# A change to a kernel

A Trainium2 kernel in raw Bass. Each change is traced through the code before it is run; then its result is given, and at the end why.

## The inputs

The reference program's inputs, by name, type and shape:

~~~text
L0_attn_x: float32 [32, 256, 128]
L0_attn_W_in: float32 [128, 512]
L0_attn_W_delta: float32 [256, 256]
L0_attn_b_delta: float32 [256]
L0_attn_W_B: float32 [256, 16]
L0_attn_W_C: float32 [256, 16]
L0_attn_A_log: float32 [256, 16]
L0_attn_D_param: float32 [256]
L0_attn_W_out: float32 [256, 128]
L0_ffn_Wg: float32 [8, 128]
L0_ffn_routing_bias: float32 [8]
L0_ffn_W1: float32 [8, 341, 128]
L0_ffn_W2: float32 [8, 341, 128]
L0_ffn_W3: float32 [8, 128, 341]
L0_ffn_Ws1: float32 [341, 128]
L0_ffn_Ws2: float32 [341, 128]
L0_ffn_Ws3: float32 [128, 341]
~~~

## The kernel

This version passes the check below. Parts that the changes do not touch are left out, as marked.

~~~python
import concourse.bass as bass
from concourse import mybir
from contextlib import ExitStack
F32 = mybir.dt.float32
F32R = mybir.dt.float32r
ALU = mybir.AluOpType
ACT = mybir.ActivationFunctionType
AX = mybir.AxisListType
P = 128
SEQ = 256
TOK = 512
TT = TOK // P
DI = 256
NH = DI // P
NS = 16
GN = 2
NG = NS // GN
NU = NG * NH
E = 8
NX = E + 1
TOPK = 4
HID = 341
NK = 24
HIDDEN = NK * P
EPS = 1e-5
GROUP = 3
GROUP_TILES = 8
GROUPS = NX // GROUP
GROUP_HID = GROUP * HID
def group_pieces():
    pieces = []
    for e in range(GROUP):
        for k in range(HID * e // P, -(-HID * (e + 1) // P)):
            pieces.append((e, k, max(HID * e, P * k), min(HID * (e + 1), P * (k + 1))))
    return pieces
PIECES = group_pieces()
PAIRS = len(PIECES)
NPAIR = GROUPS * PAIRS
TILES = [[(GROUP_TILES * grp + k, PAIRS * grp + n) for n, (of, k, _, _) in enumerate(PIECES) if of == e]
         for grp in range(GROUPS) for e in range(GROUP)]
LAST_EXPERT = [max(e for e in range(NX) if k in dict(TILES[e])) for k in range(NK)]
DA_RING = 8
HB_RING = 4
BB_RING = 4
GATED_RING = 8
S_RING = 3
GATE_STEPS = 12
ABSENT = -3.0e38
CHOSEN = 3.0e38
TABLE_OF = {"soft": "natural_log_exp_and_others", "decay": "natural_log_exp_and_others",
            "gate_exp": "natural_log_exp_and_others", "wi": "silu_and_others", "wi_res": "silu_and_others",
            "silu": "silu_and_others"}
EV_STEPS = 1 + E * TT
W3_STEPS = NX * TT
SP_ORDER = """
c:bbc.3.4.5.6.7 c:load_cur.0 d:b_out.0 m:load_x.0 d:bbc.0.1.2 b:store.0
"""
PE_ORDER = """
b:w3.30 d:turn.0 b:w3.31 d:turn.1.2 b:w3.32 d:turn.3 c:x1T.0 b:w3.33.34.35 d:turn.4 c:h12.0 d:turn.5 c:h12.1
c:gate.0 c:h12.2.3 d:wi_res.0 c:w3.0.1.2.3 d:turn.6.7 c:h12.4.5 d:turn.8 c:h12.6 d:turn.9 c:h12.7 c:w3.4.5.6
d:turn.10 c:h12.8 d:turn.11 c:w3.7 c:h12.9 d:turn.12 c:h12.10 d:turn.13 c:h12.11 d:wi_res.1 c:h12.12 c:w3.8.9.10
d:turn.14.15 c:w3.11 c:h12.13 e:xT.0 d:turn.16 c:h12.14 d:turn.17.18 c:w3.12.13.14.15 e:wi.0 c:h12.15.16
d:turn.19 e:wi.1 d:turn.20 c:h12.17 d:turn.21.22 c:w3.16.17.18 d:turn.23 e:bt.0 c:w3.19 e:dz.0 c:h12.18 e:dz.1
d:turn.24 c:w3.20 d:turn.25 c:w3.21 c:h12.19 c:w3.22 d:turn.26.27 c:w3.23 c:h12.20 d:turn.28.29.30 c:h12.21
d:turn.31 c:h12.22 d:yT.0 c:w3.24 d:yT.1 c:w3.25 e:ct.0 c:w3.26.27 c:h12.23 d:wo.0 c:w3.28.29
"""
ACT_ORDER = """
c:gate_exp.0 d:decay.9 c:silu.3 d:ud.0 c:silu.4.5.6.7 d:ud.1 d:decay.10 d:wi_res.0 c:silu.8.9.10.11.12
d:wi_res.1 d:decay.11.12 c:silu.13.14 e:xT.0 e:wi.0 c:silu.15 e:wi.1 c:silu.16.17 d:decay.13.14.15 e:bt.0 m:xn.0
e:zb.0 c:silu.18 e:zb.1 e:soft.0 c:silu.19.20.21.22 e:decay.0.1.2 c:silu.23 e:decay.3.4.5 e:first.0.1 e:decay.6
d:x1n.0 e:decay.7 d:x1T.0 d:xh.0 d:silu.0.1.2 e:decay.8
"""
DVE_ORDER = """
d:scan.2.3 c:xl.0 d:sum.3.4 b:ev.8 d:sum.5 c:gated.0.1 c:gate.0 c:gated.2 d:scan.4.5 c:gated.3 d:sum.6 c:ev.0
c:gated.4 d:sum.7.8 c:gated.5.6 d:sum.9 c:ginv.0 d:scan.6 c:gated.7 d:scan.7 d:sum.10 c:gated.8 d:sum.11 c:ev.1
c:gated.9 d:sum.12 c:gated.10 d:sum.13 d:scan.8 c:gated.11 d:scan.9 c:gated.12 d:sum.14.15 c:ev.2 d:sum.16
c:gated.13.14 d:sum.17 d:scan.10.11 d:sum.18 c:gated.15 c:ev.3 d:sum.19.20.21.22 c:gated.16.17 d:scan.12
d:sum.23 c:ev.4 d:scan.13.14 d:sum.24.25 c:gated.18 d:scan.15 f:ln.0 d:sum.26.27.28 c:gated.19 d:sum.29
c:gated.20 d:sum.30.31 c:ev.5 d:z.0 c:gated.21 d:z.1 e:c.0 c:ev.6 c:gated.22 e:scan.0.1 d:x1.0 c:gated.23 c:ev.7
e:sum.2
"""
POOL_ORDER = """
c:dbu.11.12.13.14.15 d:delta.0 d:du.0 d:dbu.0.1.2 c:ymul.0 d:dbu.3 c:rstd1.0 d:dbu.4.5.6 c:gem.0 d:dbu.7
m:rstd.0 c:w.0 d:dbu.8.9.10
"""
def orders():
    steps = {}
    for engine, text in (("sp", SP_ORDER), ("pe", PE_ORDER), ("act", ACT_ORDER), ("dve", DVE_ORDER),
                         ("pool", POOL_ORDER)):
        steps[engine] = []
        for entry in text.split():
            part, step = entry.split(":")
            step, *args = step.split(".")
            steps[engine] += [(part, step, int(arg)) for arg in args]
    return steps
def mamba_moe_kernel(nc, x, w_in, w_delta, b_delta, w_b, w_c, a_log, d_param, w_out, wg_t, bias, w1_all,
                     w2_all, w3_all, sel_states, sel_experts, out):
    NT = x.shape[0] * x.shape[1] // TOK
    steps = orders()
    SIDE = ("xT", "wi", "wi_res", "dz", "bt", "ct", "yT", "wo", "x1T", "gate")
    SHIFT = {"f": 1, "m": 0, "e": -1, "d": -2, "c": -3, "b": -4}
    USED = {part for engine in steps for part, _, _ in steps[engine]}
    FIRST = -1
    LAST = NT - 1 - min(SHIFT[part] for part in USED)
    READS = {"xT": "xT", "wi": "wi", "wi_res": "wi_res", "zb": "dz", "bt": "bt", "c": "ct", "z": "yT", "x1": "wo",
             "x1T": "x1T", "gate": "gate"}
    FILLED_IN = {(step, arg): part for part, step, arg in steps["pe"] if step in SIDE}
    LATE = any(FILLED_IN[READS[step], arg] != part for engine in ("act", "dve")
               for part, step, arg in steps[engine] if step in READS)
    LOOP = (1 + LATE - min(SHIFT[part] for part in USED), NT - 1)
    def body_parts(j):
        return "".join(part for part, shift in SHIFT.items() if 0 <= j + shift < NT)
    ALL = body_parts(LOOP[0])
    def side_uses(parts):
        return [(p, s, a) for p, s, a in steps["pe"] if s in SIDE and p in parts]
    def side_before(j, looped=False):
        if looped:
            return side_before(LOOP[0]) - LOOP[0] * len(side_uses(ALL))
        return sum(len(side_uses(body_parts(i))) for i in range(FIRST, j))
    ctx = ExitStack()
    with ctx:
        def sb(name, shape, dt=F32):
            return ctx.enter_context(nc.sbuf_tensor(name, shape, dt))
        def bank(name):
            return ctx.enter_context(nc.psum_tensor(name, [P, 512], F32))
        def sem(name):
            return ctx.enter_context(nc.semaphore(name))
# ... lines 128 to 133 left out
        a_sb = sb("a_sb", [P, NH, NS])
# ... lines 135 to 138 left out
        w1h = sb("w1h", [P, HIDDEN], F32R)
        w1l = sb("w1l", [P, HIDDEN], F32R)
        w2h = sb("w2h", [P, HIDDEN], F32R)
        w2l = sb("w2l", [P, HIDDEN], F32R)
# ... lines 143 to 145 left out
        xn = sb("xn", [P, TT, P])
# ... lines 147 to 149 left out
        soft = sb("soft", [P, NH, TOK])
        delta = sb("delta", [P, NH, TOK])
        y = sb("y", [P, NH, TOK])
        du = sb("du", [P, NH, TOK])
        cbT = sb("cbT", [2 * NS, TOK])
        c_sb = sb("c_sb", [P, TT, NS])
        bbc = sb("bbc", [P, BB_RING, GN * TOK])
        decay = sb("decay", [P, DA_RING, GN, TOK])
        hb = sb("hb", [P, HB_RING, GN, TOK])
        acc = sb("acc", [P, TT, DI])
        one = sb("one", [P, 1])
        stats = {t: sb(f"stats_{t}", [P, TT, 6]) for t in ("x", "x1")}
        mv = {t: sb(f"mv_{t}", [P, TT, 2]) for t in ("x", "x1")}
        veps = {t: sb(f"veps_{t}", [P, TT]) for t in ("x", "x1")}
        negm = {t: sb(f"negm_{t}", [P, TT]) for t in ("x", "x1")}
        rstd = {t: sb(f"rstd_{t}", [P, TT]) for t in ("x", "x1")}
        shift = {t: sb(f"shift_{t}", [P, TT]) for t in ("x", "x1")}
        x1 = sb("x1", [P, TT, P])
        x1n = sb("x1n", [P, TT, P])
        x1nT = sb("x1nT", [P, TOK])
        xh = sb("xh", [P, TOK], F32R)
        xl = sb("xl", [P, TOK], F32R)
# ... lines 172 to 175 left out
        gem = sb("gem", [P, TT, E])
        gsum = sb("gsum", [P, TT])
        ginv = sb("ginv", [P, TT])
        w = sb("w", [P, TT, E])
        s = sb("s", [P, S_RING, TOK])
        gated = sb("gated", [P, GATED_RING, TOK])
        stage = gated[:, :, :].rearrange("p a t -> p (a t)")[:, 0:HIDDEN]
        stage_in = stage.rearrange("p (g c) -> p g c", g=GROUPS)[:, :, 0:GROUP_HID]
        stage_pad = stage.rearrange("p (g c) -> p g c", g=GROUPS)[:, :, GROUP_HID:]
        w3_by_group = w3_sb[:, :, :].rearrange("p (g n) d -> p g n d", g=GROUPS)
        o = sb("o", [P, TT, P])
        b_rows = nc.dram_tensor("b_rows", [NS * TOK], F32, kind="Internal").ap()
        h1_bank = [bank(f"h1_{i}") for i in range(2)]
        h2_bank = [bank(f"h2_{i}") for i in range(2)]
        eo_bank = bank("eo_bank")
        turn_bank = [bank(f"turn_{i}") for i in range(2)]
        side = bank("side")
        consts, blank = sem("consts"), sem("blank")
        small_in = sem("small_in")
        w1_in, w2_in, w3_in = sem("w1_in"), sem("w2_in"), sem("w3_in")
        a_exped, a_ready = sem("a_exped"), sem("a_ready")
        w_hi, w_lo = sem("w_hi"), sem("w_lo")
        x_in_sem, x_cur_sem, out_stored = sem("x_in_sem"), sem("x_cur_sem"), sem("out_stored")
        ln_steps = {"x": sem("ln_steps_x"), "x1": sem("ln_steps_x1")}
        rstd_steps = {"x": sem("rstd_steps_x"), "x1": sem("rstd_steps_x1")}
        xn_ready = {"x": sem("xn_ready_x"), "x1": sem("xn_ready_x1")}
        xnT_ready, wi_ready, sres_ready = sem("xnT_ready"), sem("wi_ready"), sem("sres_ready")
        side_full = sem("side_full")
        zb_ready, soft_steps, delta_ready, du_ready = (
            sem("zb_ready"), sem("soft_steps"), sem("delta_ready"), sem("du_ready"))
        cbT_ready, b_stored, c_ready = sem("cbT_ready"), sem("b_stored"), sem("c_ready")
        bbc_in = [sem(f"bbc_in_{r}") for r in range(BB_RING)]
        dbu_ready, decay_ready, scanned = sem("dbu_ready"), sem("decay_ready"), sem("scanned")
        turned, summed = sem("turned"), sem("summed")
        first_ready = sem("first_ready")
        ud_ready, z_ready, y_ready = sem("ud_ready"), sem("z_ready"), sem("y_ready")
        x1_ready, x1T_ready, xh_ready, xl_ready = sem("x1_ready"), sem("x1T_ready"), sem("xh_ready"), sem("xl_ready")
        gate_steps, gex_ready, gem_ready, ginv_steps, w_ready = (
            sem("gate_steps"), sem("gex_ready"), sem("gem_ready"), sem("ginv_steps"), sem("w_ready"))
        h1_full, h2_full, s_ready, gated_ready = sem("h1_full"), sem("h2_full"), sem("s_ready"), sem("gated_ready")
# ... lines 216 to 218 left out
        def count(turn, per, c):
            j, back = turn
            return per * j + (per * back + c)
        def wait_before(eng, s_, turn, per, c):
            value = count(turn, per, c)
            if isinstance(value, int):
                if value <= 0:
                    return
            else:
                assert per * (LOOP[0] + turn[1]) + c > 0
            eng.wait_ge(s_, value)
        def carry_waits(eng):
            eng.nop(nofuse=True)
        def bodies(eng, program):
            for j in range(FIRST, LOOP[0]):
                program(j, body_parts(j))
            with eng.Fori(*LOOP) as j:
                program(j, ALL)
            for j in range(LOOP[1], LAST + 1):
                program(j, body_parts(j))
        def turn_of(j, part):
            return (j, SHIFT[part])
        def side_index(j, parts, part, step, arg):
            filled = FILLED_IN[step, arg]
            late = SHIFT[filled] - SHIFT[part]
            if isinstance(j, int):
                return side_uses(body_parts(j - late)).index((filled, step, arg)) + 1 + side_before(j - late)
            uses = side_uses(ALL)
            return count((j, -late), len(uses), uses.index((filled, step, arg)) + 1 + side_before(0, True))
        def turned_before(grp):
            return 2 * GN * (grp - HB_RING // NH + 1)
        SMALL = 10
        CONSTS = 7
        FILLS = 2 * NS
        SUMS = 2 * FILLS - 4
        block = ctx.enter_context(nc.Block())
        @block.sync
        def _(sp_eng):
            def load_small():
# ... lines 258 to 265 left out
                for dst, src in small:
                    sp_eng.dma_start(dst, src).then_inc(small_in, 16)
                assert len(small) == SMALL
                sp_eng.wait_ge(blank, 2)
                sp_eng.dma_start(stage_in, w1_all.rearrange("p (g c) -> p g c", g=GROUPS)).then_inc(w1_in, 16)
                w3_of = w3_all.rearrange("(g c) d -> c g d", g=GROUPS)
                for n, (_, k, lo, hi) in enumerate(PIECES):
                    sp_eng.dma_start(w3_by_group[lo - k * P:hi - k * P, :, n, :], w3_of[lo:hi, :, :]).then_inc(w3_in, 16)
            def load_w2():
                sp_eng.wait_ge(w_lo, 1)
                sp_eng.dma_start(stage_in, w2_all.rearrange("p (g c) -> p g c", g=GROUPS)).then_inc(w2_in, 16)
            def program(j, parts):
                for part, step, arg in steps["sp"]:
# ... lines 279 to 300 left out
                    elif step == "bbc":
                        r = arg % BB_RING
                        if arg == 0:
                            sp_eng.wait_ge(b_stored, count(turn, 16, 16))
                            carry_waits(sp_eng)
                        wait_before(sp_eng, dbu_ready, turn, NU, NH * (arg - BB_RING) + NH)
                        carry_waits(sp_eng)
                        sp_eng.dma_start(bbc[:, r, :],
# ... lines 309 to 319 left out
        def _(pool):
            pool.memset(ident[:, :], 0.0).then_inc(consts, 1)
            pool.memset(g[:, :, E:], ABSENT).then_inc(consts, 1)
            pool.memset(needles[:, :, TOPK:], ABSENT).then_inc(consts, 1)
            pool.wait_ge(consts, 1)
            pool.affine_select(out=ident[:, :], in_=ident[:, :], compare_op=ALU.not_equal, fill=1.0, base=0,
                               pattern=[[-1, P]], channel_multiplier=1).then_inc(consts, 1)
            pool.memset(half_exp[:, :], -0.5).then_inc(consts, 1)
            pool.memset(one[:, :], 1.0).then_inc(consts, 1)
            pool.memset(decay[:, :, :, :].rearrange("p r n (b t) -> p (r n b) t", t=SEQ)[:, :, 0:1], 0.0).then_inc(consts, 1)
            pool.memset(stage_pad, 0.0).then_inc(blank, 1)
            pool.memset(w3_sb[:, :, :], 0.0).then_inc(blank, 1)
            pool.wait_ge(small_in, 16 * SMALL)
            def take_rstd(norm, turn):
                pool.wait_ge(ln_steps[norm], count(turn, 2 * TT, 2 * TT))
                wait_before(pool, xn_ready[norm], turn, TT, 0)
# ... lines 336 to 346 left out
            def program(j, parts):
                for part, step, arg in steps["pool"]:
# ... lines 349 to 355 left out
                    elif step == "delta":
                        pool.wait_ge(zb_ready, count(turn, NH, NH))
                        pool.wait_ge(soft_steps, count(turn, 4, 4))
                        pool.tensor_tensor(delta[:, :, :], delta[:, :, :], soft[:, :, :], ALU.add).then_inc(delta_ready, 1)
                    elif step == "du":
                        pool.wait_ge(delta_ready, count(turn, 1, 1))
                        pool.wait_ge(wi_ready, count(turn, NH, NH))
                        wait_before(pool, dbu_ready, turn, NU, 0)
                        pool.tensor_tensor(du[:, :, :], delta[:, :, :], u[:, :, :], ALU.mult).then_inc(du_ready, 1)
                    elif step == "dbu":
                        grp, h = divmod(arg, NH)
                        r = grp % BB_RING
                        pool.wait_ge(du_ready, count(turn, 1, 1))
                        pool.wait_ge(bbc_in[r], count(turn, 16 * NG // BB_RING, 16 * (grp // BB_RING + 1)))
                        wait_before(pool, turned, turn, FILLS, turned_before(grp))
                        pool.tensor_tensor(hb[:, arg % HB_RING, :, :],
                                           du[:, h, :].unsqueeze(1).broadcast_to((P, GN, TOK)),
                                           bbc[:, r, :].rearrange("p (n t) -> p n t", n=GN), ALU.mult).then_inc(dbu_ready, 1)
                    elif step == "ymul":
                        pool.wait_ge(z_ready, count(turn, NH, NH))
                        pool.wait_ge(sres_ready, count(turn, NH, NH))
                        pool.tensor_tensor(y[:, :, :], y[:, :, :], sres[:, :, :], ALU.mult).then_inc(y_ready, 1)
                    elif step == "gem":
                        pool.wait_ge(gex_ready, count(turn, 1, 1))
                        pool.wait_ge(gate_steps, count(turn, GATE_STEPS, GATE_STEPS))
                        wait_before(pool, w_ready, turn, 1, 0)
                        pool.tensor_tensor(gem[:, :, :], gm[:, :, :], mask[:, :, :], ALU.mult).then_inc(gem_ready, 1)
                    elif step == "w":
                        pool.wait_ge(ginv_steps, count(turn, 2, 2))
                        wait_before(pool, ev_done, turn, EV_STEPS, 0)
                        pool.tensor_tensor(w[:, :, :], gem[:, :, :],
                                           ginv[:, :].unsqueeze(2).broadcast_to((P, TT, E)), ALU.mult).then_inc(w_ready, 1)
            bodies(pool, program)
        @block.scalar
        def _(act):
            def read_side(j, parts, part, step, arg, out_ap, in_ap, func, ready):
                act.wait_ge(side_full, side_index(j, parts, part, step, arg))
                act.activation(out_ap, in_ap, func).then_inc(ready, 1)
            def normalize(norm, src, dst, turn):
                act.wait_ge(rstd_steps[norm], count(turn, 4, 4))
                for i in range(TT):
                    act.activation(dst[:, i, :], src[:, i, :], ACT.Identity, bias=shift[norm][:, i:i + 1],
                                   scale=rstd[norm][:, i:i + 1]).then_inc(xn_ready[norm], 1)
            def table_after(parts):
                used = [TABLE_OF[step] for part, step, _ in steps["act"] if part in parts and step in TABLE_OF]
                return used[-1] if used else None
            def program(j, parts):
# ... lines 403 to 405 left out
                for part, step, arg in steps["act"]:
# ... lines 407 to 424 left out
                    elif step == "xh":
                        wait_before(act, h2_full, turn, NK, 0)
                        wait_before(act, xl_ready, turn, 1, 0)
                        act.wait_ge(x1T_ready, count(turn, 1, 1))
                        act.activation(xh[:, :], side[:, :], ACT.Copy).then_inc(xh_ready, 1)
                    elif step == "wi":
                        wait_before(act, du_ready, turn, 1, 0)
# ... lines 432 to 435 left out
                    elif step == "ud":
                        act.wait_ge(wi_ready, count(turn, NH, arg + 1))
                        wait_before(act, x1_ready, turn, 1, 0)
                        act.activation(y[:, arg, :], u[:, arg, :], ACT.Copy, scale=dp_sb[:, arg:arg + 1]).then_inc(ud_ready, 1)
                    elif step == "first":
                        act.wait_ge(turned, count(turn, FILLS, arg + 1))
                        act.wait_ge(c_ready, count(turn, 1, 1))
                        wait_before(act, z_ready, turn, NH, 0)
                        for i in range(2):
                            blk = 2 * arg + i
                            act.activation(acc[:, blk, :], turn_bank[arg][:, i * DI:(i + 1) * DI], ACT.Copy,
                                           scale=c_sb[:, blk, 0:1]).then_inc(first_ready, 1)
                    elif step == "wi_res":
                        wait_before(act, y_ready, turn, 1, 0)
                        read_side(j, parts, part, step, arg, sres[:, arg, :], side[:, :], ACT.Silu, sres_ready)
                    elif step == "bt":
                        wait_before(act, b_stored, turn, 16, 0)
                        wait_before(act, c_ready, turn, 1, 0)
                        read_side(j, parts, part, step, arg, cbT[:, :], side[0:2 * NS, :], ACT.Copy, cbT_ready)
                    elif step == "zb":
                        wait_before(act, delta_ready, turn, 1, 0)
                        wait_before(act, du_ready, turn, 1, 0)
                        wait_before(act, decay_ready, turn, NS * NH, 0)
                        act.wait_ge(side_full, side_index(j, parts, part, "dz", arg))
                        act.activation(soft[:, arg, :], side[:, :], ACT.Abs, bias=bd_sb[:, arg:arg + 1]).then_inc(soft_steps, 1)
                        act.activation(delta[:, arg, :], side[:, :], ACT.Relu, bias=bd_sb[:, arg:arg + 1]).then_inc(zb_ready, 1)
                    elif step == "soft":
                        act.wait_ge(soft_steps, count(turn, 4, 2))
                        act.activation(soft[:, :, :], soft[:, :, :], ACT.Exp, scale=-1.0).then_inc(soft_steps, 1)
                        act.wait_ge(soft_steps, count(turn, 4, 3))
                        act.activation(soft[:, :, :], soft[:, :, :], ACT.Ln, bias=one[:, :]).then_inc(soft_steps, 1)
                    elif step == "decay":
                        grp, h = divmod(arg, NH)
                        act.wait_ge(delta_ready, count(turn, 1, 1))
                        wait_before(act, scanned, turn, NU, arg - DA_RING + 1)
                        for i in range(GN):
                            act.activation(
                                decay[:, arg % DA_RING, i, :].rearrange("p (b t) -> p b t", t=SEQ)[:, :, 1:],
                                delta[:, h, :].rearrange("p (b t) -> p b t", t=SEQ)[:, :, 1:],
                                ACT.Exp, scale=a_sb[:, h, GN * grp + i:GN * grp + i + 1]).then_inc(decay_ready, 1)
                    elif step == "gate_exp":
                        act.wait_ge(gate_steps, count(turn, GATE_STEPS, GATE_STEPS))
                        wait_before(act, gem_ready, turn, 1, 0)
                        act.activation(gm[:, :, :], gm[:, :, :], ACT.Exp).then_inc(gex_ready, 1)
                    elif step == "silu":
                        act.wait_ge(h1_full, count(turn, NK, arg + 1))
                        wait_before(act, gated_ready, turn, NK, arg - S_RING + 1)
                        act.activation(s[:, arg % S_RING, :], h1_bank[arg % 2][:, :], ACT.Silu).then_inc(s_ready, 1)
                    if isinstance(j, int) and j + SHIFT[part] == 0 and (step, arg) in (("zb", 1), ("decay", 9)):
                        cut_hi(step == "decay")
            def cut_hi(second):
                act.wait_ge(w2_in if second else w1_in, 16)
                dst = w2h if second else w1h
                act.activation(dst[:, :], stage, ACT.Copy).then_inc(w_hi, 1)
            act.preload_act_table_set("natural_log_exp_and_others")
            act.wait_ge(small_in, 16 * SMALL)
            act.activation(a_sb[:, :, :], a_sb[:, :, :], ACT.Exp).then_inc(a_exped, 1)
            act.wait_ge(consts, CONSTS)
            act.wait_ge(a_ready, 1)
            bodies(act, program)
        @block.vector
        def _(dve):
            def take_stats(norm, src, turn):
                for i in range(TT):
                    dve.bn_stats(stats[norm][:, i, :], src[:, i, :]).then_inc(ln_steps[norm], 1)
                for i in range(TT):
                    dve.wait_ge(ln_steps[norm], count(turn, 2 * TT, i + 1))
                    carry_waits(dve)
                    dve.bn_aggr(mv[norm][:, i, :], stats[norm][:, i, :]).then_inc(ln_steps[norm], 1)
            def side_wait(j, parts, part, step, arg):
                dve.wait_ge(side_full, side_index(j, parts, part, step, arg))
            def cut_lo(second):
                dve.wait_ge(w_hi, 2 if second else 1)
                hi, lo = (w2h, w2l) if second else (w1h, w1l)
                dve.tensor_tensor(lo[:, :], stage, hi[:, :].bitcast(F32), ALU.subtract).then_inc(w_lo, 1)
            def program(j, parts):
                for part, step, arg in steps["dve"]:
# ... lines 513 to 518 left out
                        take_stats("x", x_in, turn)
                    elif step == "c":
                        wait_before(dve, summed, turn, SUMS, 0)
                        side_wait(j, parts, part, "ct", 0)
                        dve.tensor_copy(c_sb[:, :, :], side[:, 0:TT * NS].rearrange("p (t n) -> p t n", t=TT))\
                           .then_inc(c_ready, 1)
                    elif step == "scan":
                        dve.wait_ge(decay_ready, count(turn, NS * NH, GN * (arg + 1)))
                        dve.wait_ge(dbu_ready, count(turn, NU, arg + 1))
                        states = hb[:, arg % HB_RING, :, :].rearrange("p n t -> p (n t)")
                        dve.tensor_tensor_scan(states,
                                               decay[:, arg % DA_RING, :, :].rearrange("p n t -> p (n t)"),
                                               states, 0.0, ALU.mult, ALU.add).then_inc(scanned, 1)
                    elif step == "sum":
                        n, pair = divmod(arg, 2)
                        dve.wait_ge(turned, count(turn, FILLS, arg + 1))
                        if n == 1:
                            dve.wait_ge(first_ready, count(turn, 4, 2 * pair + 2))
                        else:
# ... lines 538 to 543 left out
                    elif step == "z":
                        dve.wait_ge(ud_ready, count(turn, NH, arg + 1))
                        side_wait(j, parts, part, "yT", arg)
                        dve.tensor_tensor(y[:, arg, :], side[:, :], y[:, arg, :], ALU.add).then_inc(z_ready, 1)
                    elif step == "x1":
                        dve.wait_ge(x_cur_sem, count(turn, 16, 16))
                        wait_before(dve, xn_ready["x1"], turn, TT, 0)
                        wait_before(dve, rstd_steps["x1"], turn, 4, 0)
                        wait_before(dve, ev_done, turn, EV_STEPS, 1 - EV_STEPS)
                        side_wait(j, parts, part, "wo", 0)
                        dve.tensor_tensor(x1[:, :, :], side[:, :].rearrange("p (t d) -> p t d", t=TT), x_cur[:, :, :],
                                          ALU.add).then_inc(x1_ready, 1)
                        dve.wait_ge(x1_ready, count(turn, 1, 1))
                        take_stats("x1", x1, turn)
                    elif step == "xl":
                        dve.wait_ge(xh_ready, count(turn, 1, 1))
                        dve.tensor_tensor(xl[:, :], side[:, :], xh[:, :].bitcast(F32), ALU.subtract).then_inc(xl_ready, 1)
                    elif step == "gate":
                        def then(c, ins):
                            ins.then_inc(gate_steps, 1)
                            dve.wait_ge(gate_steps, count(turn, GATE_STEPS, c))
# ... lines 565 to 567 left out
                        wide_bias = bias_sb[:, :].unsqueeze(1).broadcast_to((P, TT, E))
                        side_wait(j, parts, part, "gate", 0)
                        wait_before(dve, gem_ready, turn, 1, 0)
                        wait_before(dve, gex_ready, turn, 1, 0)
# ... lines 572 to 590 left out
                    elif step == "ginv":
                        dve.wait_ge(gem_ready, count(turn, 1, 1))
                        wait_before(dve, w_ready, turn, 1, 0)
                        carry_waits(dve)
                        dve.tensor_reduce(gsum[:, :], gem[:, :, :], AX.X, ALU.add).then_inc(ginv_steps, 1)
                        dve.wait_ge(ginv_steps, count(turn, 2, 1))
                        dve.reciprocal(ginv[:, :], gsum[:, :]).then_inc(ginv_steps, 1)
                    elif step == "gated":
                        dve.wait_ge(h2_full, count(turn, NK, arg + 1))
                        dve.wait_ge(s_ready, count(turn, NK, arg + 1))
                        old = arg - GATED_RING
                        wait_before(dve, w3_done, turn, W3_STEPS,
                                    TT * (LAST_EXPERT[old % NK] + 1) - (W3_STEPS if old < 0 else 0))
                        dve.tensor_tensor(gated[:, arg % GATED_RING, :], h2_bank[arg % 2][:, :],
                                          s[:, arg % S_RING, :], ALU.mult).then_inc(gated_ready, 1)
                    elif step == "ev":
                        eo = eo_bank[:, :].rearrange("p (t d) -> p t d", t=TT)
                        dve.wait_ge(w3_done, count(turn, W3_STEPS, TT * (arg + 1)))
                        if arg == 0:
                            wait_before(dve, out_stored, turn, 16, 0)
                            dve.tensor_tensor(o[:, :, :], eo, x1[:, :, :], ALU.add).then_inc(ev_done, 1)
                        else:
                            dve.wait_ge(w_ready, count(turn, 1, 1))
                            dve.wait_ge(ev_done, count(turn, EV_STEPS, 1 + TT * (arg - 1)))
                            for i in range(TT):
                                dve.scalar_tensor_tensor(o[:, i, :], eo[:, i, :], w[:, i, arg - 1:arg], o[:, i, :],
                                                         ALU.mult, ALU.add).then_inc(ev_done, 1)
                    if isinstance(j, int) and j + SHIFT[part] == 0 and (step, arg) in (("c", 0), ("scan", 9)):
                        cut_lo(step == "scan")
            dve.wait_ge(a_exped, 1)
            dve.tensor_scalar(a_sb[:, :, :], a_sb[:, :, :], -1.0, None, ALU.mult).then_inc(a_ready, 1)
            dve.wait_ge(consts, CONSTS)
            bodies(dve, program)
        @block.tensor
        def _(pe):
            SIDE_READ = {"xT": (xnT_ready, 1), "wi": (wi_ready, NH), "wi_res": (sres_ready, NH), "dz": (zb_ready, NH),
# ... lines 627 to 647 left out
            def program(j, parts):
                for part, step, arg in steps["pe"]:
# ... lines 650 to 658 left out
                    elif step == "x1T":
                        pe.wait_ge(xn_ready["x1"], count(turn, TT, TT))
                        side_free(j, parts, part, step, arg)
                        for i in range(TT):
# ... lines 663 to 667 left out
                        tile = arg + (NH if step == "wi_res" else 0)
# ... lines 669 to 689 left out
                            mm = pe.transpose(side[:, i * NS:(i + 1) * NS], cbT[0:NS, i * P:(i + 1) * P],
                                              ident[0:NS, 0:NS])
                        mm.then_inc(side_full, 1)
                    elif step == "turn":
                        n, pair = divmod(arg, 2)
                        grp, i_n = divmod(n, GN)
                        pe.wait_ge(scanned, count(turn, NU, NH * (grp + 1)))
                        if n == 1:
                            pe.wait_ge(first_ready, count(turn, 4, 2 * pair + 2))
                        else:
                            wait_before(pe, summed, turn, SUMS, 2 * arg - 6 if n else 2 * pair - 2)
                        for i in range(2):
                            blk = 2 * pair + i
# ... lines 703 to 728 left out
                    elif step == "h12":
                        cols = slice(arg * P, (arg + 1) * P)
                        if arg == 0:
                            pe.wait_ge(xl_ready, count(turn, 1, 1))
                            if isinstance(j, int) and j + SHIFT[part] == 0:
                                pe.wait_ge(w_lo, 2)
                        for banks, hi, lo, free, full in ((h1_bank, w1h, w1l, s_ready, h1_full),
                                                          (h2_bank, w2h, w2l, gated_ready, h2_full)):
                            wait_before(pe, free, turn, NK, arg - 1)
                            dst = banks[arg % 2][:, :]
                            pe.matmul(dst, hi[:, cols], xh[:, :], start=True, stop=False)
                            pe.matmul(dst, hi[:, cols], xl[:, :], start=False, stop=False)
                            pe.matmul(dst, lo[:, cols], xh[:, :], start=False, stop=True).then_inc(full, 1)
                    elif step == "w3":
                        e, blk = divmod(arg, TT)
                        if isinstance(j, int) and j + SHIFT[part] == 0 and arg == 0:
                            pe.wait_ge(w3_in, 16 * PAIRS)
                        if blk == 0:
                            pe.wait_ge(gated_ready, count(turn, NK, TILES[e][-1][0] + 1))
                            wait_before(pe, ev_done, turn, EV_STEPS, 1 + TT * (e - 1) if e else 0)
                        for n, (k, pair) in enumerate(TILES[e]):
                            mm = pe.matmul(eo_bank[:, blk * P:(blk + 1) * P],
                                           gated[:, k % GATED_RING, blk * P:(blk + 1) * P], w3_sb[:, pair, :],
                                           start=(n == 0), stop=(n == len(TILES[e]) - 1))
                        mm.then_inc(w3_done, 1)
            pe.wait_ge(consts, CONSTS)
            pe.wait_ge(small_in, 16 * SMALL)
            bodies(pe, program)
def kernel(**inputs):
# ... lines 758 to 762 left out
    def join(name):
        return np.concatenate([a["L0_ffn_Ws" + name[1]], a["L0_ffn_" + name].reshape(E * HID, P)])
# ... lines 765 to 767 left out
    for part in range(3):
# ... lines 769 to 785 left out
    for name, v in laid.items():
        v = np.ascontiguousarray(v)
        arrays[f"{name}_dram"] = v
        args.append(nc.dram_tensor(f"{name}_dram", v.shape, _mybir.dt.from_np(v.dtype), kind="ExternalInput").ap())
    args.append(nc.dram_tensor("out_dram", laid["x"].shape, _mybir.dt.float32, kind="ExternalOutput").ap())
# ... lines 791 to 794 left out
~~~

## The check

Each version is built for the chip and then run in the instruction-level simulator with its race detector on. The run must end, and the outputs must be finite and agree with the reference within bounds. A version can fail by a data race, a semaphore race, a deadlock, NaN or inf, wrong values, a read of memory that it has not written, or a refusal by the build. The simulator fills memory that was never written with NaN and refuses most reads of bytes that still belong to an earlier tile. The race detector takes semaphore waits and drains, with what follows from them, as order. Queue order serves between TensorE's matmuls and transposes, except in the row-tile case below; on another engine it does not order a compute instruction's write after an earlier compute instruction's read, whatever the distance. It also counts as data races, when nothing orders them, two engines on one PSUM bank and 32-partition quadrant, reads included; two matmuls from different row tiles of one tiling mode into one bank and quadrant; and two Pool instructions in which different Q7 cores both read or both write the same 16 partitions, the cores being counted from each operand's start partition. A wait on an engine's compute instruction covers its earlier compute instructions. Most reads of SBUF or PSUM bytes last written under another tensor's name are refused, padding included.

## Change 1, to the kernel above

~~~diff
--- before.py
+++ after.py
@@ -40,48 +40,49 @@
          for grp in range(GROUPS) for e in range(GROUP)]
 LAST_EXPERT = [max(e for e in range(NX) if k in dict(TILES[e])) for k in range(NK)]
 DA_RING = 8
-HB_RING = 4
+HB_RING = 8
 BB_RING = 4
 GATED_RING = 8
 S_RING = 3
+H_RING = 3
 GATE_STEPS = 12
 ABSENT = -3.0e38
 CHOSEN = 3.0e38
-TABLE_OF = {"soft": "natural_log_exp_and_others", "decay": "natural_log_exp_and_others",
+TABLE_OF = {"soft": "natural_log_exp_and_others", "decay0": "natural_log_exp_and_others",
+            "decay1": "natural_log_exp_and_others",
             "gate_exp": "natural_log_exp_and_others", "wi": "silu_and_others", "wi_res": "silu_and_others",
             "silu": "silu_and_others"}
 EV_STEPS = 1 + E * TT
 W3_STEPS = NX * TT
 SP_ORDER = """
-c:bbc.3.4.5.6.7 c:load_cur.0 d:b_out.0 m:load_x.0 d:bbc.0.1.2 b:store.0
+f:load_x.0 f:load_cur.0 f:b_out.0 f:bbc.0.1.2.3.4.5.6.7 f:store.0
 """
 PE_ORDER = """
-b:w3.30 d:turn.0 b:w3.31 d:turn.1.2 b:w3.32 d:turn.3 c:x1T.0 b:w3.33.34.35 d:turn.4 c:h12.0 d:turn.5 c:h12.1
-c:gate.0 c:h12.2.3 d:wi_res.0 c:w3.0.1.2.3 d:turn.6.7 c:h12.4.5 d:turn.8 c:h12.6 d:turn.9 c:h12.7 c:w3.4.5.6
-d:turn.10 c:h12.8 d:turn.11 c:w3.7 c:h12.9 d:turn.12 c:h12.10 d:turn.13 c:h12.11 d:wi_res.1 c:h12.12 c:w3.8.9.10
-d:turn.14.15 c:w3.11 c:h12.13 e:xT.0 d:turn.16 c:h12.14 d:turn.17.18 c:w3.12.13.14.15 e:wi.0 c:h12.15.16
-d:turn.19 e:wi.1 d:turn.20 c:h12.17 d:turn.21.22 c:w3.16.17.18 d:turn.23 e:bt.0 c:w3.19 e:dz.0 c:h12.18 e:dz.1
-d:turn.24 c:w3.20 d:turn.25 c:w3.21 c:h12.19 c:w3.22 d:turn.26.27 c:w3.23 c:h12.20 d:turn.28.29.30 c:h12.21
-d:turn.31 c:h12.22 d:yT.0 c:w3.24 d:yT.1 c:w3.25 e:ct.0 c:w3.26.27 c:h12.23 d:wo.0 c:w3.28.29
+f:xT.0 f:wi.0 f:wi_res.0 f:wi.1 f:wi_res.1 f:bt.0 f:dz.0.1 f:ct.0
+f:turn.0.1.2.3.4.5.6.7.8.9.10.11.12.13.14.15.16.17.18.19.20.21.22.23.24.25.26.27.28.29.30.31 f:yT.0.1 f:wo.0
+f:x1T.0 f:gate.0 f:h12.0.1.2.3 f:w3.0 f:h12.4 f:w3.1.2 f:h12.5 f:w3.3 f:h12.6 f:w3.4 f:h12.7 f:w3.5.6 f:h12.8
+f:w3.7 f:h12.9.10 f:w3.8.9 f:h12.11 f:w3.10.11 f:h12.12.13 f:w3.12.13 f:h12.14 f:w3.14.15 f:h12.15.16 f:w3.16.17
+f:h12.17 f:w3.18.19 f:h12.18.19 f:w3.20 f:h12.20 f:w3.21.22.23 f:h12.21.22 f:w3.24.25 f:h12.23
+f:w3.26.27.28.29.30.31.32.33.34.35
 """
 ACT_ORDER = """
-c:gate_exp.0 d:decay.9 c:silu.3 d:ud.0 c:silu.4.5.6.7 d:ud.1 d:decay.10 d:wi_res.0 c:silu.8.9.10.11.12
-d:wi_res.1 d:decay.11.12 c:silu.13.14 e:xT.0 e:wi.0 c:silu.15 e:wi.1 c:silu.16.17 d:decay.13.14.15 e:bt.0 m:xn.0
-e:zb.0 c:silu.18 e:zb.1 e:soft.0 c:silu.19.20.21.22 e:decay.0.1.2 c:silu.23 e:decay.3.4.5 e:first.0.1 e:decay.6
-d:x1n.0 e:decay.7 d:x1T.0 d:xh.0 d:silu.0.1.2 e:decay.8
+f:xn.0 f:xT.0 f:wi.0 f:wi_res.0 f:ud.0 f:wi.1 f:wi_res.1 f:ud.1 f:bt.0 f:zb.0.1 f:soft.0 f:decay0.0
+f:decay1.0.1.2.3.4.5.6.7 f:decay0.1 f:decay1.8 f:decay0.2 f:decay1.9 f:first.0.1 f:decay0.3 f:decay1.10
+f:decay0.4 f:decay1.11 f:decay0.5 f:decay1.12 f:decay0.6 f:decay1.13 f:decay0.7 f:decay1.14 f:decay0.8
+f:decay1.15 f:decay0.9.10.11.12.13.14.15 f:x1n.0 f:x1T.0 f:xh.0 f:silu.0 f:gate_exp.0
+f:silu.1.2.3.4.5.6.7.8.9.10.11.12.13.14.15.16.17.18.19.20.21.22.23
 """
 DVE_ORDER = """
-d:scan.2.3 c:xl.0 d:sum.3.4 b:ev.8 d:sum.5 c:gated.0.1 c:gate.0 c:gated.2 d:scan.4.5 c:gated.3 d:sum.6 c:ev.0
-c:gated.4 d:sum.7.8 c:gated.5.6 d:sum.9 c:ginv.0 d:scan.6 c:gated.7 d:scan.7 d:sum.10 c:gated.8 d:sum.11 c:ev.1
-c:gated.9 d:sum.12 c:gated.10 d:sum.13 d:scan.8 c:gated.11 d:scan.9 c:gated.12 d:sum.14.15 c:ev.2 d:sum.16
-c:gated.13.14 d:sum.17 d:scan.10.11 d:sum.18 c:gated.15 c:ev.3 d:sum.19.20.21.22 c:gated.16.17 d:scan.12
-d:sum.23 c:ev.4 d:scan.13.14 d:sum.24.25 c:gated.18 d:scan.15 f:ln.0 d:sum.26.27.28 c:gated.19 d:sum.29
-c:gated.20 d:sum.30.31 c:ev.5 d:z.0 c:gated.21 d:z.1 e:c.0 c:ev.6 c:gated.22 e:scan.0.1 d:x1.0 c:gated.23 c:ev.7
-e:sum.2
+f:ln.0 f:c.0 f:scan0.0 f:scan1.0 f:scan0.1 f:scan1.1 f:scan0.2 f:scan1.2 f:sum.2.3 f:scan0.3 f:scan1.3 f:sum.4
+f:scan0.4 f:scan1.4 f:sum.5.6.7 f:scan0.5 f:scan1.5 f:sum.8 f:scan0.6 f:scan1.6 f:sum.9.10.11 f:scan0.7
+f:scan1.7 f:sum.12 f:scan0.8 f:scan1.8 f:sum.13.14.15 f:scan0.9 f:scan1.9 f:sum.16 f:scan0.10 f:scan1.10
+f:sum.17.18.19 f:scan0.11 f:scan1.11 f:sum.20 f:scan0.12 f:scan1.12 f:sum.21.22.23 f:scan0.13 f:scan1.13
+f:sum.24 f:scan0.14 f:scan1.14 f:sum.25.26.27 f:scan0.15 f:scan1.15 f:sum.28.29.30.31 f:z.0.1 f:x1.0 f:xl.0
+f:gate.0 f:gated.0 f:ginv.0 f:gated.1.2.3.4.5 f:ev.0 f:gated.6.7.8 f:ev.1 f:gated.9.10.11 f:ev.2
+f:gated.12.13.14 f:ev.3 f:gated.15.16.17 f:ev.4 f:gated.18.19.20 f:ev.5 f:gated.21.22.23 f:ev.6.7.8
 """
 POOL_ORDER = """
-c:dbu.11.12.13.14.15 d:delta.0 d:du.0 d:dbu.0.1.2 c:ymul.0 d:dbu.3 c:rstd1.0 d:dbu.4.5.6 c:gem.0 d:dbu.7
-m:rstd.0 c:w.0 d:dbu.8.9.10
+f:rstd.0 f:delta.0 f:du.0 f:dbu.0.1.2.3.4.5.6.7.8.9.10.11.12.13.14.15 f:ymul.0 f:rstd1.0 f:gem.0 f:w.0
 """
 def orders():
     steps = {}
@@ -154,7 +155,7 @@
         cbT = sb("cbT", [2 * NS, TOK])
         c_sb = sb("c_sb", [P, TT, NS])
         bbc = sb("bbc", [P, BB_RING, GN * TOK])
-        decay = sb("decay", [P, DA_RING, GN, TOK])
+        decay = sb("decay", [P, DA_RING, TOK])
         hb = sb("hb", [P, HB_RING, GN, TOK])
         acc = sb("acc", [P, TT, DI])
         one = sb("one", [P, 1])
@@ -185,12 +186,12 @@
         w3_by_group = w3_sb[:, :, :].rearrange("p (g n) d -> p g n d", g=GROUPS)
         o = sb("o", [P, TT, P])
         b_rows = nc.dram_tensor("b_rows", [NS * TOK], F32, kind="Internal").ap()
-        h1_bank = [bank(f"h1_{i}") for i in range(2)]
-        h2_bank = [bank(f"h2_{i}") for i in range(2)]
+        h_bank = [bank(f"h_{i}") for i in range(H_RING)]
+        decay_bank = bank("decay_bank")
         eo_bank = bank("eo_bank")
         turn_bank = [bank(f"turn_{i}") for i in range(2)]
         side = bank("side")
-        consts, blank = sem("consts"), sem("blank")
+        consts, blank, bank_blank = sem("consts"), sem("blank"), sem("bank_blank")
         small_in = sem("small_in")
         w1_in, w2_in, w3_in = sem("w1_in"), sem("w2_in"), sem("w3_in")
         a_exped, a_ready = sem("a_exped"), sem("a_ready")
@@ -205,7 +206,9 @@
             sem("zb_ready"), sem("soft_steps"), sem("delta_ready"), sem("du_ready"))
         cbT_ready, b_stored, c_ready = sem("cbT_ready"), sem("b_stored"), sem("c_ready")
         bbc_in = [sem(f"bbc_in_{r}") for r in range(BB_RING)]
-        dbu_ready, decay_ready, scanned = sem("dbu_ready"), sem("decay_ready"), sem("scanned")
+        dbu_ready = sem("dbu_ready")
+        decay_ready = [sem(f"decay_ready_{i}") for i in range(GN)]
+        scanned = [sem(f"scanned_{i}") for i in range(GN)]
         turned, summed = sem("turned"), sem("summed")
         first_ready = sem("first_ready")
         ud_ready, z_ready, y_ready = sem("ud_ready"), sem("z_ready"), sem("y_ready")
@@ -326,7 +329,7 @@
                                pattern=[[-1, P]], channel_multiplier=1).then_inc(consts, 1)
             pool.memset(half_exp[:, :], -0.5).then_inc(consts, 1)
             pool.memset(one[:, :], 1.0).then_inc(consts, 1)
-            pool.memset(decay[:, :, :, :].rearrange("p r n (b t) -> p (r n b) t", t=SEQ)[:, :, 0:1], 0.0).then_inc(consts, 1)
+            pool.memset(decay[:, :, :].rearrange("p r (b t) -> p (r b) t", t=SEQ)[:, :, 0:1], 0.0).then_inc(consts, 1)
             pool.memset(stage_pad, 0.0).then_inc(blank, 1)
             pool.memset(w3_sb[:, :, :], 0.0).then_inc(blank, 1)
             pool.wait_ge(small_in, 16 * SMALL)
@@ -455,7 +458,8 @@
                     elif step == "zb":
                         wait_before(act, delta_ready, turn, 1, 0)
                         wait_before(act, du_ready, turn, 1, 0)
-                        wait_before(act, decay_ready, turn, NS * NH, 0)
+                        for i in range(GN):
+                            wait_before(act, decay_ready[i], turn, NU, 0)
                         act.wait_ge(side_full, side_index(j, parts, part, "dz", arg))
                         act.activation(soft[:, arg, :], side[:, :], ACT.Abs, bias=bd_sb[:, arg:arg + 1]).then_inc(soft_steps, 1)
                         act.activation(delta[:, arg, :], side[:, :], ACT.Relu, bias=bd_sb[:, arg:arg + 1]).then_inc(zb_ready, 1)
@@ -464,15 +468,15 @@
                         act.activation(soft[:, :, :], soft[:, :, :], ACT.Exp, scale=-1.0).then_inc(soft_steps, 1)
                         act.wait_ge(soft_steps, count(turn, 4, 3))
                         act.activation(soft[:, :, :], soft[:, :, :], ACT.Ln, bias=one[:, :]).then_inc(soft_steps, 1)
-                    elif step == "decay":
+                    elif step in ("decay0", "decay1"):
+                        i = int(step[-1])
                         grp, h = divmod(arg, NH)
                         act.wait_ge(delta_ready, count(turn, 1, 1))
-                        wait_before(act, scanned, turn, NU, arg - DA_RING + 1)
-                        for i in range(GN):
-                            act.activation(
-                                decay[:, arg % DA_RING, i, :].rearrange("p (b t) -> p b t", t=SEQ)[:, :, 1:],
-                                delta[:, h, :].rearrange("p (b t) -> p b t", t=SEQ)[:, :, 1:],
-                                ACT.Exp, scale=a_sb[:, h, GN * grp + i:GN * grp + i + 1]).then_inc(decay_ready, 1)
+                        wait_before(act, scanned[i], turn, NU, arg if i == 0 else arg - DA_RING + 1)
+                        dst = decay_bank[:, :] if i == 0 else decay[:, arg % DA_RING, :]
+                        act.activation(dst.rearrange("p (b t) -> p b t", t=SEQ)[:, :, 1:],
+                                       delta[:, h, :].rearrange("p (b t) -> p b t", t=SEQ)[:, :, 1:],
+                                       ACT.Exp, scale=a_sb[:, h, GN * grp + i:GN * grp + i + 1]).then_inc(decay_ready[i], 1)
                     elif step == "gate_exp":
                         act.wait_ge(gate_steps, count(turn, GATE_STEPS, GATE_STEPS))
                         wait_before(act, gem_ready, turn, 1, 0)
@@ -480,9 +484,9 @@
                     elif step == "silu":
                         act.wait_ge(h1_full, count(turn, NK, arg + 1))
                         wait_before(act, gated_ready, turn, NK, arg - S_RING + 1)
-                        act.activation(s[:, arg % S_RING, :], h1_bank[arg % 2][:, :], ACT.Silu).then_inc(s_ready, 1)
-                    if isinstance(j, int) and j + SHIFT[part] == 0 and (step, arg) in (("zb", 1), ("decay", 9)):
-                        cut_hi(step == "decay")
+                        act.activation(s[:, arg % S_RING, :], h_bank[2 * arg % H_RING][:, :], ACT.Silu).then_inc(s_ready, 1)
+                    if isinstance(j, int) and j + SHIFT[part] == 0 and (step, arg) in (("zb", 1), ("decay1", 9)):
+                        cut_hi(step == "decay1")
             def cut_hi(second):
                 act.wait_ge(w2_in if second else w1_in, 16)
                 dst = w2h if second else w1h
@@ -491,6 +495,7 @@
             act.wait_ge(small_in, 16 * SMALL)
             act.activation(a_sb[:, :, :], a_sb[:, :, :], ACT.Exp).then_inc(a_exped, 1)
             act.wait_ge(consts, CONSTS)
+            act.wait_ge(bank_blank, 1)
             act.wait_ge(a_ready, 1)
             bodies(act, program)
         @block.vector
@@ -522,13 +527,13 @@
                         side_wait(j, parts, part, "ct", 0)
                         dve.tensor_copy(c_sb[:, :, :], side[:, 0:TT * NS].rearrange("p (t n) -> p t n", t=TT))\
                            .then_inc(c_ready, 1)
-                    elif step == "scan":
-                        dve.wait_ge(decay_ready, count(turn, NS * NH, GN * (arg + 1)))
+                    elif step in ("scan0", "scan1"):
+                        i = int(step[-1])
+                        dve.wait_ge(decay_ready[i], count(turn, NU, arg + 1))
                         dve.wait_ge(dbu_ready, count(turn, NU, arg + 1))
-                        states = hb[:, arg % HB_RING, :, :].rearrange("p n t -> p (n t)")
-                        dve.tensor_tensor_scan(states,
-                                               decay[:, arg % DA_RING, :, :].rearrange("p n t -> p (n t)"),
-                                               states, 0.0, ALU.mult, ALU.add).then_inc(scanned, 1)
+                        states = hb[:, arg % HB_RING, i, :]
+                        dve.tensor_tensor_scan(states, decay_bank[:, :] if i == 0 else decay[:, arg % DA_RING, :],
+                                               states, 0.0, ALU.mult, ALU.add).then_inc(scanned[i], 1)
                     elif step == "sum":
                         n, pair = divmod(arg, 2)
                         dve.wait_ge(turned, count(turn, FILLS, arg + 1))
@@ -601,7 +606,7 @@
                         old = arg - GATED_RING
                         wait_before(dve, w3_done, turn, W3_STEPS,
                                     TT * (LAST_EXPERT[old % NK] + 1) - (W3_STEPS if old < 0 else 0))
-                        dve.tensor_tensor(gated[:, arg % GATED_RING, :], h2_bank[arg % 2][:, :],
+                        dve.tensor_tensor(gated[:, arg % GATED_RING, :], h_bank[(2 * arg + 1) % H_RING][:, :],
                                           s[:, arg % S_RING, :], ALU.mult).then_inc(gated_ready, 1)
                     elif step == "ev":
                         eo = eo_bank[:, :].rearrange("p (t d) -> p t d", t=TT)
@@ -615,8 +620,10 @@
                             for i in range(TT):
                                 dve.scalar_tensor_tensor(o[:, i, :], eo[:, i, :], w[:, i, arg - 1:arg], o[:, i, :],
                                                          ALU.mult, ALU.add).then_inc(ev_done, 1)
-                    if isinstance(j, int) and j + SHIFT[part] == 0 and (step, arg) in (("c", 0), ("scan", 9)):
-                        cut_lo(step == "scan")
+                    if isinstance(j, int) and j + SHIFT[part] == 0 and (step, arg) in (("c", 0), ("scan1", 9)):
+                        cut_lo(step == "scan1")
+            dve.memset(decay_bank[:, :].rearrange("p (b t) -> p b t", t=SEQ)[:, :, 0:1], 0.0).then_inc(bank_blank, 1)
+            dve.wait_ge(bank_blank, 1)
             dve.wait_ge(a_exped, 1)
             dve.tensor_scalar(a_sb[:, :, :], a_sb[:, :, :], -1.0, None, ALU.mult).then_inc(a_ready, 1)
             dve.wait_ge(consts, CONSTS)
@@ -693,7 +700,7 @@
                     elif step == "turn":
                         n, pair = divmod(arg, 2)
                         grp, i_n = divmod(n, GN)
-                        pe.wait_ge(scanned, count(turn, NU, NH * (grp + 1)))
+                        pe.wait_ge(scanned[i_n], count(turn, NU, NH * (grp + 1)))
                         if n == 1:
                             pe.wait_ge(first_ready, count(turn, 4, 2 * pair + 2))
                         else:
@@ -732,10 +739,12 @@
                             pe.wait_ge(xl_ready, count(turn, 1, 1))
                             if isinstance(j, int) and j + SHIFT[part] == 0:
                                 pe.wait_ge(w_lo, 2)
-                        for banks, hi, lo, free, full in ((h1_bank, w1h, w1l, s_ready, h1_full),
-                                                          (h2_bank, w2h, w2l, gated_ready, h2_full)):
-                            wait_before(pe, free, turn, NK, arg - 1)
-                            dst = banks[arg % 2][:, :]
+                        for half, hi, lo, full in ((0, w1h, w1l, h1_full), (1, w2h, w2l, h2_full)):
+                            if half:
+                                wait_before(pe, s_ready, turn, NK, arg)
+                            else:
+                                wait_before(pe, gated_ready, turn, NK, arg - 1)
+                            dst = h_bank[(2 * arg + half) % H_RING][:, :]
                             pe.matmul(dst, hi[:, cols], xh[:, :], start=True, stop=False)
                             pe.matmul(dst, hi[:, cols], xl[:, :], start=False, stop=False)
                             pe.matmul(dst, lo[:, cols], xh[:, :], start=False, stop=True).then_inc(full, 1)
~~~

### Trace

1. Hunks in order.
- Constants: `HB_RING` 4 to 8, new `H_RING = 3`, `TABLE_OF` gains `decay0`/`decay1`. All order strings now use part `f` only.
- Buffers: `decay` loses its `GN` axis; `h_bank` (3 banks) replaces four; `decay_bank` is new; `bank_blank` is new; `decay_ready` and `scanned` become pairs.
- Pool: the memset of `decay` is reshaped.
- ACT: `zb` waits, `decay0`/`decay1`, `silu` bank index, `cut_hi` trigger, `bank_blank` wait.
- DVE: `scan0`/`scan1`, `gated` bank index, `cut_lo` trigger, memset of `decay_bank`.
- PE: the `turn` wait, and the `h12` waits and bank.

2. Loop bounds. `USED` is {f}, so the minimum shift is 1. Every filler and every reader is in `f`, so `LATE` is False and `LOOP = (0, NT-1)`. `LAST = NT-2`. The body at j=-1 is turn 0, the loop covers turns 1 to NT-1, and the tail `range(NT-1, NT-1)` is empty. The assertion in `wait_before` becomes `per + c > 0`. With NU=16: `bbc.0` gives 16-6=10; `decay1.0` 16-7=9; `dbu.0` 32-12=20; `x1` 33-32=1; `gated.0` gives 36+4-36=4; `h12.0` 24-1=23. All are positive. `side_index` in the loop is N*j + idx + 1 + N, which for j=0 equals the side uses of turn 0 plus idx+1, as it must.

3. Space. `hb` grows by 4*2*512*4 = 16 KiB and `decay` shrinks from 32 KiB to 16 KiB, for a net of zero. PSUM: h 3, decay 1, eo 1, turn 2, side 1, eight 2 KiB banks, which is the whole PSUM by the Trainium skill's PSUM page. Three semaphores are added.

4. `hb` ring. `dbu` 8 (grp 4) overwrites slot 0, last used by group 0. `turned_before(4)` = 4*(4-4+1) = 4, so turns 0 to 3 are done, and those are all reads of group 0, both n. For grp 7 the value is 16, turns 0 to 15, groups 0 to 3. At grp 0 of the next turn: 32j-12 = 20 turns of the previous one, groups 0 to 4; slots 0 and 1 last held group 4. Right. Turns follow both `scanned` waits, so the in-place scans are covered.

5. `decay_bank`: can ACT write while DVE reads? `decay0.k` waits `scanned[0]` at NU*turn + k, so `scan0.(k-1)` has completed. `scan0.k` waits `decay_ready[0]` at k+1. At k=0 of the next turn the wait is for all 16 earlier scans. ACT and DVE therefore alternate strictly, which the bank-collision rule on the PSUM page needs. Columns 0 and 256 come from the DVE memset; ACT waits `bank_blank` before any body, and DVE waits on it itself. ACT writes `[:, :, 1:]`, so the zeros remain and all 512 columns are written before the first read. Writes are fp32, legal for both engines. The scan takes one tensor from PSUM and one from SBUF, within the limit of one PSUM input, and both start at partition 0.

6. `decay` ring for i=1. `decay1.8` waits `scanned[1]` ≥ 1, i.e. `scan1.0`, the reader of slot 0; `decay1.15` waits 8. The Pool memset zeroes columns 0 and 256 of every slot, and the seven `consts` increments are unchanged. A scan over 512 elements with decay 0 at 0 and 256 resets each sequence exactly where the joined scan did.

7. `h_bank`. Let q = 2*arg + half. The earlier user of the bank is q-3. Half 0: q-3 = 2(arg-2)+1, h2 of arg-2, read by `gated`; the wait is `gated_ready` ≥ arg-1. Half 1: q-3 = 2(arg-1), read by `silu`; the wait is `s_ready` ≥ arg. Values: arg 2 half 0 uses bank 1, last h2.0, waits 1. Arg 1 half 1 uses bank 0, last h1.0, waits 1. Arg 23 half 1 is q=47, bank 2, last q=44, h1.22, waits 23. Across turns 48 is divisible by 3, so `h12.0` half 0 reuses the bank of q=45 (`gated.22`) and waits 24j-1 = 23; half 1 waits all 24 silus. The readers index `2*arg % 3` and `(2*arg+1) % 3`, the same banks.

8. Does the scan phase deadlock? ACT issues `decay0.0`, `decay1.0` to `.7`, then `decay0.1` (needs scan0.0), `decay1.8`, `decay0.2`, `decay1.9`, `first.0.1`. DVE reaches scan1.2 using decay0.2 and decay1.2, both before `first`. `first.0` needs turn.0, which needs `scanned[0]` ≥ 2: met. `sum.2` needs turn.2: `scanned[1]` ≥ 2 and `first_ready` ≥ 2, met. `decay0.3` then needs scan0.2, done. Turn.4 needs `scanned[0]` ≥ 4 and `summed` ≥ 2; scan0.3 precedes `sum.4`. `dbu.8` needs four turns, already drained by `sum.2.3`; `dbu.14` needs 16, and DVE did `sum.24` before scan0.14. Last: `sum.28` needs `scanned[0]` ≥ 16, from scan0.15. `bbc.7` needs `dbu_ready` ≥ 8, which takes bbc 0 to 3 only.

9. Weight cutting. In turn 0 `cut_hi` runs after `zb.1`, `cut_lo` after `c.0`, then `load_w2` (needs `w_lo` 1) fills `stage`. ACT stops in `cut_hi(True)` after `decay1.9` until `w2_in`. The call site of `load_w2` is left out. `w_lo` 1 needs the x, small and w1 loads; attached to any step up to `bbc.7` it is reached, since dbu 0 to 7 need no turn. `gated.0` overwrites `stage` only after `h2_full`, and PE passed `w_lo` ≥ 2 first.

10. Expert phase. `silu.0` precedes `gate_exp.0`; it needs h12.0, after `xl` and gate on PE, and not the gating result. `gated.0` precedes `ginv.0`, which needs `gate_exp` and Pool `gem`; both are reachable. `ev.0` follows gated.5 and needs w3.3, before h12.6 on PE. `w3.4` needs 6 gated and `ev_done` ≥ 1. `h12.10` needs gated 9 (`gated.8`, before `ev.1`), and `gated.8` needs `w3_done` ≥ 4. `w3.8` needs `ev_done` ≥ 5: `ev.1` needs w3.7, earlier. Middle: h12.16 needs gated 15, and `gated.14` reuses tile 6, last expert 2, `w3_done` ≥ 12, met. `gated.16` needs 16, after `ev.3`. `gated.18` needs 20, w3.19 precedes h12.18. `gated.21` needs 24; w3.23 precedes h12.21. h12.23 needs gated 22. The three final evictions follow gated.23. No cycle.

11. Side bank. The PE order is xT, wi.0, wi_res.0, wi.1, wi_res.1, bt, dz.0.1, ct, yT, wo, x1T, gate, and ACT and DVE read in that same order. `side_free` is left out, so its exact waits for the new neighbours (wi.0 then wi_res.0) are not visible; `SIDE_READ` is keyed by step with a count per turn. Is `u` safe when ACT rewrites it in the next turn after `ud` read it? That `wi` waits `side_full`, which PE reaches only after `wo`, `y_ready`, `z_ready` and so `ud_ready`. Ordered.

12. Remaining waits. `zb` now waits both `decay_ready[i]` at NU, covering all reads of `delta`. `first` writes `acc` after the previous `z_ready`. `turn` banks: turn.2 waits `first_ready` 2, and turn.4 waits `summed` 2. Each semaphore pair is incremented by one engine, with monotone waits.

13. Weighing. No printed line shows a fault. The riskiest new access is ACT's Exp into the single `decay_bank` beside DVE's scan of it, closed by `wait_before(act, scanned[i], turn, NU, arg if i == 0 ...)` together with the `bank_blank` wait. What remains uncertain is the unseen lines of `side_free` and the `load_w2` call. The forecast is a pass.

Verdict before the run: it passes the check (chance of passing: 86 in 100).

### Result

The version passed the check.

## Why change 1 passed

A near version failed with a semaphore race:

~~~text
SemaphoreRace: Pool (I-214) waits for semaphore $100 consts >= 1, which can be met by Pool (I-208) (incremented it to 1) and also by Pool (I-208) (incremented it to 1), Pool (I-209) (incremented it to 2), Pool (I-210) (incremented it to 4): on hardware the wait may pass after either.
~~~

From that version to this one:

~~~diff
--- before.py
+++ after.py
@@ -192,5 +192,5 @@
         turn_bank = [bank(f"turn_{i}") for i in range(2)]
         side = bank("side")
-        consts, blank = sem("consts"), sem("blank")
+        consts, blank, bank_blank = sem("consts"), sem("blank"), sem("bank_blank")
         small_in = sem("small_in")
         w1_in, w2_in, w3_in = sem("w1_in"), sem("w2_in"), sem("w3_in")
@@ -252,5 +252,5 @@
             return 2 * GN * (grp - HB_RING // NH + 1)
         SMALL = 10
-        CONSTS = 8
+        CONSTS = 7
         FILLS = 2 * NS
         SUMS = 2 * FILLS - 4
@@ -496,4 +496,5 @@
             act.activation(a_sb[:, :, :], a_sb[:, :, :], ACT.Exp).then_inc(a_exped, 1)
             act.wait_ge(consts, CONSTS)
+            act.wait_ge(bank_blank, 1)
             act.wait_ge(a_ready, 1)
             bodies(act, program)
@@ -622,5 +623,6 @@
                     if isinstance(j, int) and j + SHIFT[part] == 0 and (step, arg) in (("c", 0), ("scan1", 9)):
                         cut_lo(step == "scan1")
-            dve.memset(decay_bank[:, :].rearrange("p (b t) -> p b t", t=SEQ)[:, :, 0:1], 0.0).then_inc(consts, 1)
+            dve.memset(decay_bank[:, :].rearrange("p (b t) -> p b t", t=SEQ)[:, :, 0:1], 0.0).then_inc(bank_blank, 1)
+            dve.wait_ge(bank_blank, 1)
             dve.wait_ge(a_exped, 1)
             dve.tensor_scalar(a_sb[:, :, :], a_sb[:, :, :], -1.0, None, ALU.mult).then_inc(a_ready, 1)
~~~

The easiest place to break was setup. The new `decay_bank` needs its first columns zeroed by DVE, while Pool counts its own setup steps on `consts`. Pool's `pool.wait_ge(consts, 1)` must mean that the memset of `ident` is done before `affine_select` reads it.

In the near version the DVE memset also incremented `consts`, with `CONSTS = 8`. The total of 8 was right, but the wait for 1 could also be met by the DVE increment. The message names the Pool wait (I-214) and lists Pool increments to 1, 2 and 4. The skipped value 3 is likely the DVE increment, which the message does not name.

In this version `.then_inc(bank_blank, 1)` leaves seven Pool increments on `consts`, `CONSTS = 7`, and no other producer. DVE alone increments `bank_blank`. ACT's wait on it covers the Exp writes, and DVE's own wait covers its later scans.

The deciding rule comes from the message: a wait must not be one that either of two different unordered increments can meet. Harm on a chip was not run. The GPSIMD page has each core finish its share of one instruction before starting the next, and both accesses to `ident` start at partition 0, so harm is unclear.

During the loop, `arg if i == 0` in the `scanned[i]` wait keeps ACT and DVE apart on the bank.

The trace in hindsight. The forecast was right. Steps 5 and 7 decided most of it: the strict alternation on `decay_bank` and the three-bank ring both recount.

Step 2 is false in "gated.0 gives 36+4-36=4": `old % NK` is 16, whose last expert is 6, so the value is 36+28-36 = 28, still positive. Step 12 says "covering all reads of `delta`": `decay_ready` covers the Exp reads directly, and Pool's `du` read is also covered by `du_ready`.

Steps 5 and 6 noted `bank_blank` and the seven `consts` increments, but never asked whether Pool's wait for 1 has a single producer. Steps 9 and 11 rested on the left-out `load_w2` call and `side_free`; the pass settles both doubts in the simulator only.

To carry over. When setup work is added on another engine, check every intermediate wait on the semaphore it would increment, not only the final total: an early threshold that meant one engine's first step can then be met by the newcomer.
